# A change to a kernel

A Trainium2 kernel in raw Bass. Each change is traced through the code before it is run; then its result is given, and at the end why.

## The inputs

From the reference program:

~~~python
kernel_name = 'mk_decoder_preln_d1_seqx_r4_2f26c4'
~~~

The reference program's inputs, by name, type and shape:

~~~text
x: float32 [1, 2048, 256]
ctx_1024: float32 [1, 1601, 256]
L0_attn_W_qkv: float32 [256, 768]
L0_attn_b_qkv: float32 [768]
L0_attn_ln_w: float32 [256]
L0_attn_ln_b: float32 [256]
L0_xattn_Wq: float32 [256, 256]
L0_xattn_bq: float32 [256]
L0_xattn_Wk: float32 [256, 256]
L0_xattn_bk: float32 [256]
L0_xattn_Wv: float32 [256, 256]
L0_xattn_bv: float32 [256]
L0_xattn_Wo: float32 [256, 256]
L0_xattn_bo: float32 [256]
L0_ffn_Wq: float32 [256, 256]
L0_ffn_bq: float32 [256]
L0_ffn_Wk: float32 [256, 256]
L0_ffn_bk: float32 [256]
L0_ffn_Wv: float32 [256, 256]
L0_ffn_bv: float32 [256]
L0_ffn_Wo: float32 [256, 256]
L0_ffn_bo: float32 [256]
L0_ffn_router_w: float32 [256, 1]
L0_ffn_router_b: float32 [1]
L0_ffn_W1: float32 [4, 256, 1024]
L0_ffn_b1: float32 [4, 1024]
L0_ffn_W2: float32 [4, 1024, 256]
L0_ffn_b2: float32 [4, 256]
L0_ffn_ln1_g: float32 [256]
L0_ffn_ln1_b: float32 [256]
L0_ffn_ln2_g: float32 [256]
L0_ffn_ln2_b: float32 [256]
~~~

## The kernel

This version passes the check below. Parts that the changes do not touch are left out, as marked.

~~~python
import concourse.bass as bass
from concourse import mybir
from contextlib import ExitStack
def decoder_layer_kernel(nc, io, out):
    fp32, fp16, i32 = mybir.dt.float32, mybir.dt.float16, mybir.dt.int32
    ALU = mybir.AluOpType
    ACT = mybir.ActivationFunctionType
    AX = mybir.AxisListType
    P = 128
    T, C = io["x"].shape[1:]
    S_CTX = io["ctx_1024"].shape[1]
    NT = T // P
    KC = C // P
    GRP = 4
    NG = NT // GRP
    QG = GRP * P
    EPS = 1e-5
    SPAN = 64
    BAND_SCALE = 1.0 / float((C * SPAN) ** 0.5)
    H, D = 16, C // 16
    SLOT = 64
    MROW = 3 * D
    NCT = -(-S_CTX // P)
    CTX_LAST = S_CTX - (NCT - 1) * P
    ctx = ExitStack()
    with ctx:
        def sb(name, shape, dt=fp32):
            return ctx.enter_context(nc.sbuf_tensor(name, shape, dt))
        def sems(*names):
            return {n: ctx.enter_context(nc.semaphore(n)) for n in names}
        x_sb = sb("x_sb", [P, NT, C])
        src_sb = sb("src_sb", [P, NT, C])
# ... lines 33 to 36 left out
        p_arena = sb("p_arena", [P, 4 * 1024])
# ... lines 38 to 42 left out
        ROWS = ["xattn_bq", "xattn_bk", "xattn_bv", "xattn_bo", "ffn_bq", "ffn_bk", "ffn_bv", "ffn_bo",
                "ffn_router_w", "ffn_ln1_g", "ffn_ln1_b", "ffn_ln2_g", "ffn_ln2_b"]
        rows = sb("rows", [P, len(ROWS), C])
        def row(name, n=1):
            i = ROWS.index(name)
            return rows[:, i:i + n, :].rearrange("p n c -> p (n c)")
# ... lines 49 to 55 left out
        E, F = io["L0_ffn_W1"].shape[0], io["L0_ffn_W1"].shape[2]
        FC = F // P
# ... lines 58 to 60 left out
        def carve(arena, at, *shape):
            n = 1
            for k in shape:
                n *= k
            v = arena[:, at:at + n]
            if len(shape) == 2:
                v = v.rearrange("p (a b) -> p a b", b=shape[1])
            if len(shape) == 3:
                v = v.rearrange("p (a b c) -> p a b c", b=shape[1], c=shape[2])
            return v
# ... lines 71 to 79 left out
        xin = carve(p_arena, 0, 2, C)
        xT = carve(p_arena, 512, 2, KC, P)
        s_pair = [ctx.enter_context(nc.psum_tensor(f"s_pair{i}", [P, 1024], fp32)) for i in range(2)]
        singles = [ctx.enter_context(nc.psum_tensor(f"bank{i}", [P, 512], fp32)) for i in range(4, 8)]
        def bank(i):
            return s_pair[i // 2][:, (i % 2) * 512:(i % 2 + 1) * 512] if i < 4 else singles[i - 4][:, :]
# ... lines 86 to 91 left out
        def ticks(eng, n, depth, tick, head=GRP, unroll=GRP):
            loops = (n - head) // unroll
            for t in range(head):
                tick(t, t % unroll)
            with eng.Fori(head // unroll, head // unroll + loops) as g:
                for r in range(unroll):
                    tick(g * unroll + r, r)
            for t in range(head + loops * unroll, n + depth):
                tick(t, t % unroll)
        def tile_at(t, stage, n):
            if isinstance(t, int) and not 0 <= t - stage < n:
                return None
            return t - stage
        def some(t, least=1):
            return not isinstance(t, int) or t >= least
        block = ctx.enter_context(nc.Block())
        def norm_aggr(dve, ring, steps):
            dve.bn_aggr(mean_var[:, ring, :], stat6[:, ring, :]).then_inc(steps, 1)
        def norm_root(act, ring, steps, count, roots):
            act.wait_ge(steps, count + 2)
            act.activation(rstd[:, ring:ring + 1], mean_var[:, ring, 1:2], ACT.Sqrt, bias=eps_col[:, :]).then_inc(roots, 1)
        def norm_apply(dve, i, ring, source, dest, steps, count, roots):
            dve.wait_ge(roots, i + 1)
            dve.reciprocal(rstd[:, ring:ring + 1], rstd[:, ring:ring + 1]).then_inc(steps, 1)
            dve.wait_ge(steps, count + 3)
            dve.tensor_scalar(dest, source, mean_var[:, ring, 0:1], rstd[:, ring:ring + 1],
                              ALU.subtract, ALU.mult).then_inc(steps, 1)
# ... lines 119 to 122 left out
            def tick(t, r):
                if (i := tile_at(t, 3, NT)) is not None:
                    pe.wait_ge(s["band_st"], i + 1)
                    if some(i):
                        pe.wait_ge(s["band_out"], 5 * i)
                    q, prev = (r - 3) % 4, (r - 4) % 4
                    pe.matmul(bank(7)[:, 0:C], band_st[:, q % 2, 0:P], band_v[:, q, :], start=True, stop=False)
                    pe.matmul(bank(7)[:, 0:C], band_st[:, q % 2, P:2 * P], band_v[:, prev, :],
                              start=False, stop=True).then_inc(s["band_av"], 1)
                if (i := tile_at(t, 2, NT)) is not None:
                    pe.wait_ge(s["band_qkv"], 2 * i + 2)
                    if some(i):
                        pe.wait_ge(s["band_st"], i)
                    q, prev = (r - 2) % 4, (r - 3) % 4
                    for part, keys in ((0, q), (1, prev)):
                        for k in range(KC):
                            last = pe.matmul(bank(6)[:, part * P:(part + 1) * P], band_qk[:, keys, KC + k, :],
                                             band_qk[:, q, k, :], start=k == 0, stop=k == KC - 1)
                    last.then_inc(s["band_s"], 1)
                if (i := tile_at(t, 1, NT)) is not None:
                    pe.wait_ge(s["band_xT"], i + 1)
                    if some(i - 1):
                        pe.wait_ge(s["band_qkv"], 2 * (i - 1))
                    q = (r - 1) % 2
                    for f in range(4):
                        for k in range(KC):
                            pe.matmul(bank(2 + q)[:, f * P:(f + 1) * P], w_band[:, k, f * P:(f + 1) * P], xT[:, q, k, :],
                                      start=k == 0, stop=k == KC - 1)
                    for k in range(KC):
                        last = pe.matmul(bank(4 + q)[:, 0:C], xT[:, q, k, :], w_band[:, k, 2 * C:3 * C],
                                         start=k == 0, stop=k == KC - 1)
                    last.then_inc(s["band_qkv_ps"], 1)
                if (i := tile_at(t, 0, NT)) is not None:
                    pe.wait_ge(s["band_ln"], 4 * i + 4)
                    if some(i - 1):
                        pe.wait_ge(s["band_xT"], i - 1)
                    q = r % 2
                    for k in range(KC):
                        last = pe.transpose(bank(q)[:, k * P:(k + 1) * P], xin[:, q, k * P:(k + 1) * P], ident[:, :])
                    last.then_inc(s["band_xT_ps"], 1)
            ticks(pe, NT, 3, tick)
        def band_scalar(act):
            act.wait_ge(s["const"], 1)
            def tick(t, r):
                if (i := tile_at(t, 3, NT)) is not None:
                    norm_root(act, 2 + (r - 3) % 2, s["band_out"], 5 * i, s["band_root"])
                if (i := tile_at(t, 0, NT)) is not None:
                    norm_root(act, r % 2, s["band_ln"], 4 * i, s["band_ln_root"])
                    act.wait_ge(s["band_xT_ps"], i + 1)
                    if some(i - 1):
                        act.wait_ge(s["band_qkv_ps"], i - 1)
                    act.activation(xT[:, r % 2, :, :], bank(r % 2)[:, 0:C].rearrange("p (k t) -> p k t", k=KC),
                                   ACT.Copy).then_inc(s["band_xT"], 1)
            ticks(act, NT, 3, tick)
        def band_vector(dve):
# ... lines 178 to 180 left out
            def tick(t, r):
                if isinstance(t, int) and t == GRP - 1:
                    dve.wait_ge(s["ld_x"], 16)
                o = bank(7)[:, 0:C]
                q3 = (r - 3) % 2
                if (i := tile_at(t, 3, NT)) is not None:
                    dve.wait_ge(s["band_av"], i + 1)
                    dve.bn_stats(stat6[:, 2 + q3, :], o).then_inc(s["band_out"], 1)
                if (i := tile_at(t, 0, NT)) is not None:
                    dve.bn_stats(stat6[:, r % 2, :], x_sb[:, i, :]).then_inc(s["band_ln"], 1)
                    dve.wait_ge(s["band_ln"], 4 * i + 1)
                if (i := tile_at(t, 3, NT)) is not None:
                    dve.wait_ge(s["band_out"], 5 * i + 1)
                if (i := tile_at(t, 2, NT)) is not None:
                    dve.wait_ge(s["band_s"], i + 1)
                    if some(i - 1):
                        dve.wait_ge(s["band_av"], i - 1)
                    dve.tensor_tensor(band_st[:, (r - 2) % 2, :], bank(6)[:, 0:2 * P], band_mask[:, :],
                                      ALU.mult).then_inc(s["band_st"], 1)
                if tile_at(t, 3, NT) is not None:
                    norm_aggr(dve, 2 + q3, s["band_out"])
                if tile_at(t, 0, NT) is not None:
                    norm_aggr(dve, r % 2, s["band_ln"])
                if (i := tile_at(t, 3, NT)) is not None:
                    dve.wait_ge(s["band_out"], 5 * i + 2)
                    ring, c = 2 + q3, 5 * i
                    dve.scalar_tensor_tensor(band_tmp[:, q3, :], o, mean_var[:, ring, 0:1], band_rows[:, 1, :],
                                             ALU.subtract, ALU.mult).then_inc(s["band_out"], 1)
                    dve.wait_ge(s["band_root"], i + 1)
                    dve.reciprocal(rstd[:, ring:ring + 1], rstd[:, ring:ring + 1]).then_inc(s["band_out"], 1)
                    dve.wait_ge(s["band_out"], c + 4)
                    dve.wait_ge(s["band_xb"], i + 1)
                    dve.scalar_tensor_tensor(x_sb[:, i, :], band_tmp[:, q3, :], rstd[:, ring:ring + 1], x_sb[:, i, :],
                                             ALU.mult, ALU.add).then_inc(s["band_out"], 1)
                if (i := tile_at(t, 0, NT)) is not None:
                    if some(i - 1):
                        dve.wait_ge(s["band_xT_ps"], i - 1)
                    norm_apply(dve, i, r % 2, x_sb[:, i, :], xin[:, r % 2, :], s["band_ln"], 4 * i, s["band_ln_root"])
                if (i := tile_at(t, 1, NT)) is not None:
                    q = (r - 1) % 4
                    dve.wait_ge(s["band_qkv_ps"], i + 1)
                    dve.tensor_tensor(band_qk[:, q, :, :], bank(2 + q % 2).rearrange("p (f t) -> p f t", f=4),
                                      bqk_col[:, :].unsqueeze(2).broadcast_to([P, 4, P]), ALU.add).then_inc(s["band_qkv"], 1)
                    dve.tensor_tensor(band_v[:, q, :], bank(4 + q % 2)[:, 0:C], band_rows[:, 0, :],
                                      ALU.add).then_inc(s["band_qkv"], 1)
            ticks(dve, NT, 3, tick)
        def band_gpsimd(pool):
            pool.wait_ge(s["ld_band"], 16 * 5)
            def tick(t, r):
                if (i := tile_at(t, 1, NT)) is not None:
                    pool.wait_ge(s["band_ln"], 4 * i + 4)
                    pool.tensor_tensor(x_sb[:, i, :], x_sb[:, i, :], band_rows[:, 2, :], ALU.add).then_inc(s["band_xb"], 1)
            ticks(pool, NT, 1, tick)
        def weights_tensor(pe):
# ... lines 235 to 243 left out
        def weights_scalar(act):
            for w, dest in enumerate((w_xq[:, :, :], w_xkv[:, :, 0:C], w_xkv[:, :, C:2 * C], w_xo[:, :, :])):
                act.wait_ge(s["xw_ps"], w + 1)
                act.activation(dest, bank(w).rearrange("p (k n) -> p k n", k=KC), ACT.Copy).then_inc(s["xw"], 1)
        HEAD = 6
        qk32 = carve(p_arena, 1024, 2, 2 * C)
# ... lines 250 to 252 left out
        aT = carve(p_arena, 3584, 2, KC, P)
        class Stage:
            def __init__(self, name, tiles, weights, width, bias, has_q, has_kv, front=None, loaded=None, beside=False):
# ... lines 256 to 258 left out
                self.s = {n: ctx.enter_context(nc.semaphore(f"{name}_{n}")) for n in (
# ... lines 260 to 264 left out
            def rows(self, t):
                return CTX_LAST if self.loaded and isinstance(t, int) and t == NCT - 1 else P
        def stage_tensor(pe, st):
            z, f, n = st.s, st.f, st.tiles
            def tick(t, r):
                if (i := tile_at(t, f + 2, n)) is not None:
                    q, m = (r - f - 2) % 2, st.rows(i)
                    pe.wait_ge(z["xT"], i + 1)
                    if some(i - 1):
                        pe.wait_ge(z["split"], i - 1)
                    for at in range(0, st.width, 512):
                        w = min(512, st.width - at)
                        dest = bank(st.proj_banks[q]) if at == 0 else bank(5 + 2 * q)
                        for k in range(KC):
                            last = pe.matmul(dest[0:m, 0:w], st.xT[:, q, k, 0:m], st.weights[:, k, at:at + w],
                                             start=k == 0, stop=k == KC - 1)
                    last.then_inc(z["proj"], 1)
                if (i := tile_at(t, f + 1, n)) is not None:
                    q, m = (r - f - 1) % 2, st.rows(i)
                    if st.loaded:
                        pe.wait_ge(z[f"in{q}"], 16 * half(i, r - f - 1) + 16)
                    else:
                        pe.wait_ge(z["ln"], 4 * i + 4)
                    if some(i):
                        pe.wait_ge(z["xT"], i)
                    for k in range(KC):
                        last = pe.transpose(bank(st.xT_bank)[:, k * P:k * P + m], st.xin[0:m, q, k * P:(k + 1) * P], ident[0:m, 0:m])
                    last.then_inc(z["xT_ps"], 1)
                if st.front and (i := tile_at(t, 1, n)) is not None:
                    pe.wait_ge(z["aT"], i + 1)
                    if some(i):
                        pe.wait_ge(z["res"], i)
                    for k in range(KC):
                        last = pe.matmul(bank(1)[:, 0:C], aT[:, (r - 1) % 2, k, :], st.front[:, k, :],
                                         start=k == 0, stop=k == KC - 1)
                    last.then_inc(z["o_ps"], 1)
                if st.front and (i := tile_at(t, 0, n)) is not None:
                    pe.wait_ge(z["at"], i + 1)
                    if some(i):
                        pe.wait_ge(z["aT"], i)
                    for k in range(KC):
                        last = pe.transpose(bank(0)[:, k * P:(k + 1) * P], at_in[:, r % 2, k * P:(k + 1) * P], ident[:, :])
                    last.then_inc(z["aT_ps"], 1)
                if st.has_kv and (i := tile_at(t, f + 3, n)) is not None:
                    q, m = (r - f - 3) % 2, st.rows(i)
                    pe.wait_ge(z["split"], i + 1)
                    pe.wait_ge(z["copy"], i + 1)
                    if some(i):
                        pe.wait_ge(z["kop"], i)
                    for pair in range(H // 2):
                        last = pe.transpose(bank(6).bitcast(fp16)[:, pair * P:pair * P + m],
                                            k_tok[0:m, q, 2 * pair:2 * pair + 2, :].rearrange("p h s -> p (h s)"),
                                            ident16[0:m, 0:m])
                    last.then_inc(z["kT"], 1)
            return tick
        def stage_scalar(act, st):
            z, f, n = st.s, st.f, st.tiles
            def tick(t, r):
                if (i := tile_at(t, f + 1, n)) is not None:
                    q, m = (r - f - 1) % 2, st.rows(i)
                    act.wait_ge(z["xT_ps"], i + 1)
                    if some(i - 1):
                        act.wait_ge(z["proj"], i - 1)
                    act.activation(st.xT[:, q, :, 0:m], bank(st.xT_bank)[:, 0:C].rearrange("p (k t) -> p k t", k=KC)[:, :, 0:m],
                                   ACT.Copy).then_inc(z["xT"], 1)
                if st.front and (i := tile_at(t, f + 1, n)) is not None:
                    act.activation(src_sb[:, i, :], st.xin[:, (r - f - 1) % 2, :], ACT.Copy).then_inc(z["kept"], 1)
                if st.front and (i := tile_at(t, 0, n)) is not None:
                    act.wait_ge(z["aT_ps"], i + 1)
                    if some(i - 1):
                        act.wait_ge(z["o_ps"], i - 1)
                    act.activation(aT[:, r % 2, :, :], bank(0)[:, 0:C].rearrange("p (k t) -> p k t", k=KC),
                                   ACT.Copy).then_inc(z["aT"], 1)
                if (i := tile_at(t, f + 2, n)) is not None:
                    q, m = (r - f - 2) % 2, st.rows(i)
                    act.wait_ge(z["hi"], i + 1)
                    if st.has_q:
                        last = act.activation(q_tok[0:m, i, :, D:2 * D], q_tok[0:m, i, :, 0:D], ACT.Copy)
                    if st.has_kv:
                        last = act.activation(k_tok[0:m, q, :, 2 * D:3 * D], k_tok[0:m, q, :, 0:D], ACT.Copy)
                    last.then_inc(z["copy"], 1)
                if not st.loaded and (i := tile_at(t, f, n)) is not None:
                    norm_root(act, (r - f) % 2, z["ln"], 4 * i, z["root"])
                if st.has_kv and (i := tile_at(t, f + 3, n)) is not None:
                    m = st.rows(i)
                    act.wait_ge(z["kT"], i + 1)
                    act.activation(k_op[:, :, bass.ds(i * P, m)],
                                   bank(6).bitcast(fp16).rearrange("p (h t) -> p h t", t=P)[:, :, 0:m],
                                   ACT.Copy).then_inc(z["kop"], 1)
            return tick
        def stage_vector(dve, st):
# ... lines 356 to 358 left out
            def tick(t, r):
                i, b = tile_at(t, f + 2, n), None if st.loaded else tile_at(t, f, n)
                if i is not None:
                    q, m = (r - f - 2) % 2, st.rows(i)
                    dve.wait_ge(z["proj"], i + 1)
                    dve.tensor_tensor(st.qk[0:m, q, 0:first], bank(st.proj_banks[q])[0:m, 0:first], row(st.bias, first // C)[0:m, :],
                                      ALU.add).then_inc(z["sum"], 1)
                if st.front and b is not None:
                    dve.wait_ge(z["o_ps"], b + 1)
                    dve.wait_ge(z["res_bias"], b + 1)
                    dve.tensor_tensor(x_sb[:, b, :], bank(1)[:, 0:C], x_sb[:, b, :], ALU.add).then_inc(z["res"], 1)
                    dve.wait_ge(z["res"], b + 1)
                if i is not None and st.has_kv:
                    v_ps = bank(5 + 2 * q)[0:m, 0:C] if first == 2 * C else bank(st.proj_banks[q])[0:m, C:2 * C]
                    dve.tensor_tensor(v_aug[0:m, i, :, 0:D], v_ps.rearrange("p (h d) -> p h d", h=H),
                                      row(st.bias, 3)[0:m, first:first + C].rearrange("p (h d) -> p h d", h=H)
                                      if st.has_q else row(st.bias, 2)[0:m, C:2 * C].rearrange("p (h d) -> p h d", h=H),
                                      ALU.add)
                if b is not None:
                    dve.bn_stats(stat6[:, (r - f) % 2, :], x_sb[:, b, :]).then_inc(z["ln"], 1)
                    dve.wait_ge(z["ln"], 4 * b + 1)
                if i is not None:
                    dve.wait_ge(z["sum"], i + 1)
                    parts = []
                    if st.has_q:
                        parts.append((q_tok[0:m, i, :, :], 2 * D, st.qk[0:m, q, 0:C].rearrange("p (h d) -> p h d", h=H)))
                    if st.has_kv:
                        if some(i - 1):
                            dve.wait_ge(z["kT"], i - 1)
                        parts.append((k_tok[0:m, q, :, :], D, st.qk[0:m, q, ck:ck + C].rearrange("p (h d) -> p h d", h=H)))
                    for op, _, full in parts:
                        last = dve.tensor_copy(op[:, :, 0:D], full)
                    last.then_inc(z["hi"], 1)
                    dve.wait_ge(z["hi"], i + 1)
                    for op, lo, full in parts:
                        last = dve.tensor_tensor(op[:, :, lo:lo + D], full, op[:, :, 0:D], ALU.subtract)
                    last.then_inc(z["split"], 1)
                if not st.loaded and (i := tile_at(t, f, n)) is not None:
                    norm_aggr(dve, (r - f) % 2, z["ln"])
                    if some(i - 1):
                        dve.wait_ge(z["xT_ps"], i - 1)
                        if st.front:
                            dve.wait_ge(z["kept"], i - 1)
                    norm_apply(dve, i, (r - f) % 2, x_sb[:, i, :], st.xin[:, (r - f) % 2, :], z["ln"], 4 * i, z["root"])
            return tick
        def stage_gpsimd(pool, st):
            z, f, n = st.s, st.f, st.tiles
            def tick(t, r):
                if st.front and (i := tile_at(t, 0, n)) is not None:
                    if some(i - 1):
                        pool.wait_ge(z["aT_ps"], i - 1)
                    pool.tensor_tensor(x_sb[:, i, :], x_sb[:, i, :], row("xattn_bo"), ALU.add).then_inc(z["res_bias"], 1)
                    pool.tensor_copy(at_in[:, r % 2, :], attn_tok[:, i, :]).then_inc(z["at"], 1)
            ticks(pool, n, f + 3, tick, HEAD, 2)
        def half(i, r):
            return i // 2 if isinstance(i, int) else (i - r % 2) // 2
        def stage_sync(sp, st):
            z, n = st.s, st.tiles
            def tick(t, r):
                m = st.rows(t)
                if some(t - 1):
                    sp.wait_ge(z["xT_ps"], t - 1)
                sp.dma_start(xin[0:m, r % 2, :], st.loaded[bass.ds(t * P, m), :]).then_inc(z[f"in{r % 2}"], 16)
            ticks(sp, n, 0, tick, HEAD, 2)
        ctx_kv = Stage("ctx", NCT, w_xkv, 2 * C, "xattn_bk", has_q=False, has_kv=True, loaded=io["ctx_1024"][0])
        cross_q = Stage("xq", NT, w_xq, C, "xattn_bq", has_q=True, has_kv=False, beside=True)
        self_qkv = Stage("self", NT, w_fqkv, 3 * C, "ffn_bq", has_q=True, has_kv=True, front=w_xo)
        def run_stage(eng, tick_of, st):
            ticks(eng, st.tiles, st.f + 3, tick_of(eng, st), HEAD, 2)
        def run_beside(eng, tick_of, a, b):
            tick_a, tick_b = tick_of(eng, a), tick_of(eng, b)
            def tick(t, r):
                tick_a(t, r)
                tick_b(t, r)
            ticks(eng, a.tiles, b.tiles - a.tiles + 3, tick, HEAD, 2)
        JOBS = NG * H // 2
        AHEAD = 8
        UNITS = 16
        SCALE = float(D) ** -0.5
# ... lines 438 to 446 left out
        class Attention:
            def __init__(self, name, keys):
# ... lines 449 to 452 left out
                self.s = {n: ctx.enter_context(nc.semaphore(f"{name}_{n}")) for n in (
# ... lines 454 to 457 left out
            def builds_at(self, h):
                return {1: ("qa", 2 * h + 3), self.first_ends + 1: ("qb", 2 * h + 2),
                        self.first_ends + 3: ("qa", 2 * h + 4), self.second_ends + 1: ("qb", 2 * h + 3)}
            def maxima_at(self, h, kt, quarter=None):
                first, last = (4 * kt, 4 * kt + 4) if quarter is None else (4 * kt + quarter, 4 * kt + quarter + 1)
                total = 2 * 2 * UNITS
                return [(2 * h + 2 + i // (2 * UNITS), i // 2 % UNITS, i % 2)
                        for i in range(AHEAD + total * first // (4 * self.n), AHEAD + total * last // (4 * self.n))]
            def unit_at(self, h, kt, head):
                return 4 * (self.n * h + kt) + head
        def max_bank_of(r, u, j):
            return max_bank[(2 * UNITS * r + 2 * u + j) % 3]
        def build_count(kind, n):
            if isinstance(n, int) and (kind, n) in (("qa", 0), ("qb", JOBS - 1)):
                return 1 if n == 0 else 2 * JOBS
            return 2 * n if kind == "qa" else 2 * n + 3
        def exists(n):
            return not isinstance(n, int) or n < JOBS
        def steps(eng, step):
            step(0, 0)
            with eng.Fori(0, NG - 1) as g:
                for h in range(1, 4):
                    step(g, h)
                step(g + 1, 0)
            for h in range(1, 4):
                last = step(NG - 1, h)
            return last
        def before(g, h):
            return (g, h - 1) if h else None if isinstance(g, int) and g == 0 else (g - 1, 3)
        FIRST_BUILDS = [("qa", 0), ("qa", 1), ("qb", 0), ("qa", 2), ("qb", 1)]
        def attention_tensor(pe, at):
            z = at.s
            def build(kind, g, r):
                n, pair, tile0 = 8 * g + r, r % 8, 4 * g + 4 * (r // 8)
                if kind == "qb":
                    pe.wait_ge(z["job"], n + 1)
                for q in range(GRP):
                    last = pe.matmul(misc[:, q * P:(q + 1) * P], q_op[:, tile0 + q, pair * P:(pair + 1) * P], ident16[:, :],
                                     start=True, stop=True)
                last.then_inc(z["q_ps"], 1)
# ... lines 498 to 530 left out
            def turn_sums(g, h):
                pe.wait_ge(z["o_sb"], 4 * g + h + 1)
                for q in range(GRP):
                    last = pe.transpose(misc[:, q * P:(q + 1) * P], o_sb[:, q * P:(q + 1) * P], ident[:, :])
                last.then_inc(z["oT"], 1)
# ... lines 536 to 577 left out
        def attention_scalar(act, at):
            z = at.s
            def read_build(kind, g, r):
                act.wait_ge(z["q_ps"], build_count(kind, 8 * g + r))
                if kind == "qa":
                    for j in range(2):
                        rows = slice(SLOT * j, SLOT * (j + 1))
                        last = act.activation(q_max[j][rows, r % 2, :], misc[rows, :], ACT.Copy)
                else:
                    last = act.activation(q_exp[:, (r // 2) % 2, r % 2, :], misc, ACT.Copy)
                last.then_inc(z["q_op"], 1)
            def read_sums(g, h):
                act.wait_ge(z["pv"], at.n * (4 * g + h + 1))
                act.activation(o_sb[:, :], o_bank, ACT.Copy).then_inc(z["o_sb"], 1)
            for kind, r in FIRST_BUILDS:
                read_build(kind, 0, r)
            def step(g, h):
                it, last_step = 4 * g + h, before(g, h)
                for kt, m in at.tiles:
                    for head in range(4):
                        k = at.unit_at(h, kt, head)
                        act.wait_ge(z["score"], 4 * at.n * 4 * g + k + 1)
                        if head == 0 and (kt >= 2 or last_step):
                            act.wait_ge(z["pv"], at.n * it + kt - 1)
                        act.activation(prob[0:m, k % 8, :], score_bank[k % 3][0:m, :], ACT.Exp, scale=SCALE).then_inc(z["exp"], 1)
                    if kt in at.builds_at(h):
                        kind, r = at.builds_at(h)[kt]
                        if exists(8 * g + r):
                            read_build(kind, g, r)
                    if kt == 0 and last_step:
                        read_sums(*last_step)
            steps(act, step)
            read_sums(NG - 1, 3)
        def attention_vector(dve, at):
            z = at.s
            dve.memset(rden[:, :], 1.0).then_inc(z["out"], 1)
            def maxima(g, r, u, j):
                n, (_, width) = 8 * g + r, at.chunks[u % 4]
                dve.wait_ge(z["max_ps"], 2 * (UNITS * n + u) + j + 1)
                dve.tensor_reduce(neg_max[:, r % 2, u // 4, j, u % 4:u % 4 + 1], max_bank_of(r, u, j)[:, 0:width], AX.X, ALU.max,
                                  negate=True).then_inc(z["max"], 1)
                if u == UNITS - 1 and j == 1:
                    dve.wait_ge(z["max"], 2 * UNITS * (n + 1))
                    dve.tensor_reduce(q_tok[:, bass.ds(4 * g + 4 * (r // 8), GRP), 2 * (r % 8):2 * (r % 8) + 2, MROW],
                                      neg_max[:, r % 2, :, :, :], AX.X, ALU.min).then_inc(z["job"], 1)
            def result(g, h):
                it = 4 * g + h
                sums = misc.rearrange("p (q h d) -> p q h d", q=GRP, h=4)
                dve.wait_ge(z["oT"], it + 1)
                dve.reciprocal(rden[:, :].rearrange("p (q h) -> p q h", h=4), sums[:, :, :, D]).then_inc(z["recip"], 1)
                dve.wait_ge(z["recip"], it + 1)
                dve.tensor_tensor(attn_tok[:, bass.ds(4 * g, GRP), h * 4 * D:(h + 1) * 4 * D].rearrange("p q (h d) -> p q h d", h=4),
                                  sums[:, :, :, 0:D],
                                  rden[:, :].rearrange("p (q h) -> p q h", h=4).unsqueeze(3).broadcast_to([P, GRP, 4, D]),
                                  ALU.mult).then_inc(z["out"], 1)
            for r in range(3):
                for u in range(UNITS if r < 2 else AHEAD // 2):
                    for j in range(2):
                        maxima(0, r, u, j)
            def step(g, h):
                last_step = before(g, h)
                for kt, _ in at.tiles:
                    for r, u, j in at.maxima_at(h, kt):
                        if exists(8 * g + r):
                            maxima(g, r, u, j)
                    if kt == 2 and last_step:
                        result(*last_step)
            steps(dve, step)
            result(NG - 1, 3)
        cross = Attention("cross", S_CTX)
        selfa = Attention("selfa", T)
        post = sems(*("post_" + n for n in ("at", "bias", "aT_ps", "aT", "o_ps", "ln", "root", "norm", "apply", "product", "key")))
        post_sum = band_tmp
        product = xin[:, 0, :]
        key = carve(p_arena, 1024, NT)
        def post_gpsimd(pool):
            pool.wait_ge(selfa.s["out"], 4 * NG + 1)
            def tick(t, r):
                if (i := tile_at(t, 0, NT)) is not None:
                    if some(i - 1):
                        pool.wait_ge(post["post_aT_ps"], i - 1)
                    pool.tensor_tensor(src_sb[:, i, :], src_sb[:, i, :], row("ffn_bo"), ALU.add).then_inc(post["post_bias"], 1)
                    pool.tensor_copy(at_in[:, r % 2, :], attn_tok[:, i, :]).then_inc(post["post_at"], 1)
            ticks(pool, NT, 2, tick, HEAD, 2)
        def post_tensor(pe):
            z = post
            def tick(t, r):
                if (i := tile_at(t, 0, NT)) is not None:
                    pe.wait_ge(z["post_at"], i + 1)
                    if some(i):
                        pe.wait_ge(z["post_aT"], i)
                    for k in range(KC):
                        last = pe.transpose(bank(0)[:, k * P:(k + 1) * P], at_in[:, r % 2, k * P:(k + 1) * P], ident[:, :])
                    last.then_inc(z["post_aT_ps"], 1)
                if (i := tile_at(t, 1, NT)) is not None:
                    pe.wait_ge(z["post_aT"], i + 1)
                    if some(i - 1):
                        pe.wait_ge(z["post_ln"], 3 * (i - 1) - 2)
                    for k in range(KC):
                        last = pe.matmul(bank(1 + (r - 1) % 2)[:, 0:C], aT[:, (r - 1) % 2, k, :], w_fo[:, k, :], start=k == 0, stop=k == KC - 1)
                    last.then_inc(z["post_o_ps"], 1)
            ticks(pe, NT, 2, tick, HEAD, 2)
        def post_scalar(act):
            z = post
            def tick(t, r):
                if (i := tile_at(t, 0, NT)) is not None:
                    act.wait_ge(z["post_aT_ps"], i + 1)
                    if some(i - 1):
                        act.wait_ge(z["post_o_ps"], i - 1)
                    act.activation(aT[:, r % 2, :, :], bank(0)[:, 0:C].rearrange("p (k t) -> p k t", k=KC),
                                   ACT.Copy).then_inc(z["post_aT"], 1)
                if (i := tile_at(t, 1, NT)) is not None:
                    q = (r - 1) % 2
                    act.wait_ge(z["post_ln"], 3 * i + 3)
                    act.activation(rstd[:, q:q + 1], mean_var[:, q, 1:2], ACT.Sqrt, bias=eps_col[:, :]).then_inc(z["post_root"], 1)
            ticks(act, NT, 2, tick, HEAD, 2)
        def post_vector(dve):
            z = post
            def tick(t, r):
                i, b = tile_at(t, 1, NT), tile_at(t, 2, NT)
                q, p = (r - 1) % 2, (r - 2) % 2
                if i is not None:
                    if some(i - 1):
                        dve.wait_ge(z["post_norm"], i - 1)
                    dve.wait_ge(z["post_o_ps"], i + 1)
                    dve.wait_ge(z["post_bias"], i + 1)
                    dve.tensor_tensor(post_sum[:, q, :], bank(1 + q)[:, 0:C], src_sb[:, i, :], ALU.add).then_inc(z["post_ln"], 1)
                if b is not None:
                    dve.wait_ge(z["post_root"], b + 1)
                    dve.reciprocal(rstd[:, p:p + 1], rstd[:, p:p + 1]).then_inc(z["post_apply"], 1)
                    dve.scalar_tensor_tensor(post_sum[:, p, :], post_sum[:, p, :], mean_var[:, p, 0:1], row("ffn_ln1_g"),
                                             ALU.subtract, ALU.mult).then_inc(z["post_apply"], 1)
                if i is not None:
                    dve.wait_ge(z["post_ln"], 3 * i + 1)
                    dve.bn_stats(stat6[:, q, :], post_sum[:, q, :]).then_inc(z["post_ln"], 1)
                if b is not None:
                    dve.wait_ge(z["post_apply"], 2 * b + 2)
                    dve.scalar_tensor_tensor(src_sb[:, b, :], post_sum[:, p, :], rstd[:, p:p + 1], row("ffn_ln1_b"),
                                             ALU.mult, ALU.add).then_inc(z["post_norm"], 1)
                    if i is not None:
                        dve.wait_ge(z["post_ln"], 3 * i + 2)
                    if some(b):
                        dve.wait_ge(z["post_key"], b)
                    dve.wait_ge(z["post_norm"], b + 1)
                    dve.tensor_tensor(product, src_sb[:, b, :], row("ffn_router_w"), ALU.mult).then_inc(z["post_product"], 1)
                elif i is not None:
                    dve.wait_ge(z["post_ln"], 3 * i + 2)
                if i is not None:
                    dve.bn_aggr(mean_var[:, q, :], stat6[:, q, :]).then_inc(z["post_ln"], 1)
                if b is not None:
                    dve.wait_ge(z["post_product"], b + 1)
                    dve.tensor_reduce(key[:, bass.ds(b, 1)], product, AX.X, ALU.add).then_inc(z["post_key"], 1)
            ticks(dve, NT, 2, tick, HEAD, 2)
        moe = sems(*("moe_" + n for n in ("weights", "consts", "const_f", "route", "rank_ps", "count_ps", "token_ps",
                                          "rows_stored", "in0", "in1", "res0", "res1", "xT_ps", "xT", "w1", "w2", "b1", "h_ps", "relu",
                                          "y_ps", "kept", "apply", "stored0", "stored1", "ln", "root", "xb")))
        NS = NT + E - 1
        x_rows = nc.dram_tensor("x_rows", [T, C], fp32).ap()
        res_rows = nc.dram_tensor("res_rows", [T, C], fp32).ap()
        w1_sb = k_op[:, :, :].rearrange("p a b -> p (a b)").bitcast(fp32)
        w2_sb = v_aug[:, :, :, :].rearrange("p t h d -> p (t h d)")
        WIDE = KC * F
        w1_use = carve(q_arena, 0, KC, F)
        w2_use = carve(q_arena, WIDE, FC, C)
        hidden = carve(q_arena, 2 * WIDE, 2, FC, P)
        xs_in = carve(q_arena, 2 * WIDE + 2 * F, 2, C)
        xsT = carve(q_arena, 2 * WIDE + 2 * F + 2 * C, 2, KC, P)
        y_out = carve(q_arena, 2 * WIDE + 2 * F + 4 * C, 2, C)
        b2_rows = w_fqkv[:, :, :].rearrange("p k n -> p (k n)")[:, 0:E * C]
        x_kept = carve(q_arena, 2 * WIDE + 2 * F + 6 * C, 2, C)
# ... lines 748 to 750 left out
        def small(*shape):
            n = 1
            for k in shape:
                n *= k
            cut[0] += n
            return carve(p_arena, cut[0] - n, *shape)
# ... lines 757 to 762 left out
        after, slot_f = small(NS, E), small(NS)
# ... lines 764 to 774 left out
        def moe_sync(sp):
            z = moe
            def by_tile(rows):
                return rows.rearrange("(t p) c -> p t c", p=P)
# ... lines 779 to 786 left out
            for g in range(NG):
                sp.wait_ge(post["post_norm"], GRP * (g + 1))
                sp.dma_start(by_tile(x_rows)[:, GRP * g:GRP * (g + 1), :], src_sb[:, GRP * g:GRP * (g + 1), :]).then_inc(z["moe_rows_stored"], 16)
            sp.wait_ge(z["moe_stored0"], 16 * (NS - NS // 2))
            sp.wait_ge(z["moe_stored1"], 16 * (NS // 2))
        def moe_constants(pool):
# ... lines 793 to 798 left out
            pool.affine_select(out=before_token, in_=before_token, compare_op=ALU.is_ge, fill=0.0, base=-1,
                               pattern=[[1, P]], channel_multiplier=-1).then_inc(z["moe_consts"], 1)
            pool.wait_ge(self_qkv.s["ln"], 4 * NT)
            pool.tensor_tensor(x_sb[:, :, :], x_sb[:, :, :], row("ffn_ln2_b").unsqueeze(1).broadcast_to([P, NT, C]),
                               ALU.add).then_inc(moe["moe_xb"], 1)
        def moe_gpsimd(pool):
            z = moe
# ... lines 806 to 841 left out
            def tick(t, r):
                if (i := tile_at(t, 2, NS)) is not None:
                    q = (r - 2) % 2
                    pe.wait_ge(z["moe_xT"], i + 1)
                    pe.wait_ge(z["moe_w1"], i + 1)
                    if some(i - 1):
                        pe.wait_ge(z["moe_relu"], FC * (i - 1))
                    for c in range(FC):
                        for k in range(KC):
                            last = pe.matmul(bank(2 * q + c // 4)[:, (c % 4) * P:(c % 4 + 1) * P], w1_use[:, k, c * P:(c + 1) * P],
                                             xsT[:, q, k, :], start=k == 0, stop=k == KC - 1)
                        last.then_inc(z["moe_h_ps"], 1)
                if (i := tile_at(t, 1, NS)) is not None:
                    q = (r - 1) % 2
                    pe.wait_ge(z[f"moe_in{q}"], 16 * half(i, r - 1) + 16)
                    if some(i - 1):
                        pe.wait_ge(z["moe_xT"], i - 1)
                    for k in range(KC):
                        last = pe.transpose(bank(4 + 3 * q)[:, k * P:(k + 1) * P], xs_in[:, q, k * P:(k + 1) * P], ident[:, :])
                    last.then_inc(z["moe_xT_ps"], 1)
                if (i := tile_at(t, 3, NS)) is not None:
                    q = (r - 3) % 2
                    pe.wait_ge(z["moe_relu"], FC * (i + 1))
                    pe.wait_ge(z["moe_w2"], i + 1)
                    if some(i - 1):
                        pe.wait_ge(z["moe_ln"], 3 * (i - 1) - 2)
                    for c in range(FC):
                        last = pe.matmul(bank(5 + q)[:, 0:C], hidden[:, q, c, :], w2_use[:, c, :], start=c == 0, stop=c == FC - 1)
                    last.then_inc(z["moe_y_ps"], 1)
            ticks(pe, NS, 3, tick, HEAD, 2)
        def moe_scalar(act):
            z = moe
            act.wait_ge(z["moe_weights"], 16 * 3)
            act.wait_ge(s["ld_small"], 16 * 2)
            act.wait_ge(z["moe_route"], ROUTED)
            def tick(t, r):
                if (i := tile_at(t, 1, NS)) is not None:
                    e = act.value_load(slot_expert[0:1, bass.ds(i, 1)], min_val=0, max_val=E - 1)
                if (i := tile_at(t, 2, NS)) is not None:
                    q = (r - 2) % 2
                    act.wait_ge(z["moe_b1"], i + 1)
                    for c in range(FC):
                        if c % 4 == 0:
                            act.wait_ge(z["moe_h_ps"], FC * i + c + 4)
                        act.activation(hidden[:, q, c, :], bank(2 * q + c // 4)[:, (c % 4) * P:(c % 4 + 1) * P], ACT.Relu,
                                       bias=b1_use[:, c:c + 1]).then_inc(z["moe_relu"], 1)
                if (i := tile_at(t, 1, NS)) is not None:
                    act.activation(w1_use.rearrange("p k f -> p (k f)"), w1_sb[:, bass.ds(e * WIDE, WIDE)], ACT.Copy).then_inc(z["moe_w1"], 1)
                    if some(i):
                        act.wait_ge(z["moe_relu"], FC * i)
                    act.activation(b1_use[:, :], b1_col[:, :, :].rearrange("p e c -> p (e c)")[:, bass.ds(e * FC, FC)],
                                   ACT.Copy).then_inc(z["moe_b1"], 1)
                if (i := tile_at(t, 3, NS)) is not None:
                    q = (r - 3) % 2
                    act.wait_ge(z["moe_ln"], 3 * i + 3)
                    act.activation(rstd[:, q:q + 1], mean_var[:, q, 1:2], ACT.Sqrt, bias=eps_col[:, :]).then_inc(z["moe_root"], 1)
            ticks(act, NS, 3, tick, HEAD, 2)
        ROUTED, CHOSEN, ONE_HOT = 35, 9, 26
        def moe_vector(dve):
# ... lines 901 to 960 left out
            dve.wait_ge(z["moe_route"], 23 + E)
            dve.tensor_reduce(slot_f, after[:, :, 1:E], AX.X, ALU.add).then_inc(z["moe_route"], 1)
            dve.wait_ge(z["moe_route"], 24 + E)
            dve.tensor_copy(slot_expert, slot_f).then_inc(z["moe_route"], 1)
            dve.wait_ge(z["moe_token_ps"], 1)
            dve.tensor_scalar(empty, token_ps, 0.0, float(T + 1), ALU.is_equal, ALU.mult).then_inc(z["moe_route"], 1)
            dve.wait_ge(z["moe_route"], 26 + E)
            dve.tensor_tensor(token_f, token_ps, empty, ALU.add).then_inc(z["moe_route"], 1)
            dve.wait_ge(z["moe_route"], 27 + E)
            dve.tensor_scalar(gather_f, token_f, -1.0, float(T - 1), ALU.add, ALU.min).then_inc(z["moe_route"], 1)
            dve.tensor_scalar(token_f, token_f, -1.0, None, ALU.add).then_inc(z["moe_route"], 1)
            dve.wait_ge(z["moe_route"], 28 + E)
            dve.tensor_copy(gather_row, gather_f).then_inc(z["moe_route"], 1)
# ... lines 974 to 977 left out
            def tick(t, r):
                expert_of = {}
                for stage in (1, 2):
                    if (i := tile_at(t, stage, NS)) is not None:
                        expert_of[stage] = dve.value_load(slot_expert[0:1, bass.ds(i, 1)], min_val=0, max_val=E - 1)
                if (i := tile_at(t, 1, NS)) is not None:
                    dve.wait_ge(z["moe_xT_ps"], i + 1)
                    dve.tensor_copy(xsT[:, (r - 1) % 2, :, :], bank(4 + 3 * ((r - 1) % 2))[:, 0:C].rearrange("p (k t) -> p k t", k=KC)).then_inc(z["moe_xT"], 1)
                if (i := tile_at(t, 4, NS)) is not None:
                    q = r % 2
                    dve.wait_ge(z["moe_root"], i + 1)
                    dve.reciprocal(rstd[:, q:q + 1], rstd[:, q:q + 1]).then_inc(z["moe_apply"], 1)
                    dve.scalar_tensor_tensor(y_out[:, q, :], y_out[:, q, :], mean_var[:, q, 0:1], row("ffn_ln2_g"),
                                             ALU.subtract, ALU.mult).then_inc(z["moe_apply"], 1)
                    dve.wait_ge(z["moe_apply"], 3 * i + 2)
                    dve.wait_ge(z[f"moe_res{q}"], 16 * half(i, r) + 16)
                    dve.scalar_tensor_tensor(y_out[:, q, :], y_out[:, q, :], rstd[:, q:q + 1], res_in[:, q, :],
                                             ALU.mult, ALU.add).then_inc(z["moe_apply"], 1)
                if (i := tile_at(t, 3, NS)) is not None:
                    q = (r - 3) % 2
                    dve.wait_ge(z["moe_y_ps"], i + 1)
                    dve.wait_ge(z["moe_kept"], i + 1)
                    if some(i - 1):
                        dve.wait_ge(z[f"moe_stored{q}"], 16 * half(i - 2, r - 3) + 16)
                    dve.tensor_tensor(y_out[:, q, :], bank(5 + q)[:, 0:C], x_kept[:, q, :], ALU.add).then_inc(z["moe_ln"], 1)
                    dve.wait_ge(z["moe_ln"], 3 * i + 1)
                    dve.bn_stats(stat6[:, q, :], y_out[:, q, :]).then_inc(z["moe_ln"], 1)
                    dve.wait_ge(z["moe_ln"], 3 * i + 2)
                if (b := tile_at(t, 1, NS)) is not None:
                    dve.tensor_tensor(x_kept[:, (r - 1) % 2, :], xs_in[:, (r - 1) % 2, :], b2_rows[:, bass.ds(expert_of[1] * C, C)],
                                      ALU.add).then_inc(z["moe_kept"], 1)
                if i is not None:
                    dve.bn_aggr(mean_var[:, q, :], stat6[:, q, :]).then_inc(z["moe_ln"], 1)
                if (i := tile_at(t, 2, NS)) is not None:
                    dve.tensor_copy(w2_use.rearrange("p c n -> p (c n)"), w2_sb[:, bass.ds(expert_of[2] * WIDE, WIDE)]).then_inc(z["moe_w2"], 1)
            ticks(dve, NS, 4, tick, HEAD, 2)
        @block.sync
        def _(sp):
# ... lines 1016 to 1025 left out
            for n in ROWS:
                v = io["L0_" + n]
                v = v.rearrange("c o -> (c o)") if len(v.shape) == 2 else v
                sp.dma_start(row(n), v.partition_broadcast(P)).then_inc(s["ld_rows"], 16)
            sp.dma_start(b1_col[:, :, :], io["L0_ffn_b1"].rearrange("e (c p) -> p e c", p=P),
                         allow_slow_non_contiguous=True).then_inc(s["ld_small"], 16)
# ... lines 1032 to 1097 left out
            pe.wait_ge(s["k_const"], 8)
            pe.wait_ge(s["ld_fw"], 16 * 4)
            run_stage(pe, stage_tensor, self_qkv)
            pe.wait_ge(self_qkv.s["split"], NT)
            pe.wait_ge(self_qkv.s["copy"], NT)
            pe.wait_ge(self_qkv.s["kop"], NT)
            pe.wait_ge(s["q_const"], 4)
            attention_tensor(pe, selfa)
            pe.wait_ge(selfa.s["out"], 4 * NG + 1)
            post_tensor(pe)
            moe_tensor(pe)
        @block.scalar
        def _(act):
            band_scalar(act)
            weights_scalar(act)
            run_beside(act, stage_scalar, ctx_kv, cross_q)
            attention_scalar(act, cross)
            run_stage(act, stage_scalar, self_qkv)
            attention_scalar(act, selfa)
            post_scalar(act)
            moe_scalar(act)
        @block.vector
        def _(dve):
            band_vector(dve)
            dve.wait_ge(s["ld_rows"], 16 * len(ROWS))
            dve.wait_ge(s["xw_ps"], 4)
            run_beside(dve, stage_vector, ctx_kv, cross_q)
            attention_vector(dve, cross)
            run_stage(dve, stage_vector, self_qkv)
            attention_vector(dve, selfa)
            post_vector(dve)
            moe_vector(dve)
_NAMES = ["x", "ctx_1024"] + ["L0_attn_" + n for n in ("W_qkv", "b_qkv", "ln_w", "ln_b")] + \
    ["L0_xattn_" + n for n in ("Wq", "bq", "Wk", "bk", "Wv", "bv", "Wo", "bo")] + \
    ["L0_ffn_" + n for n in ("Wq", "bq", "Wk", "bk", "Wv", "bv", "Wo", "bo", "router_w", "router_b",
                             "W1", "b1", "W2", "b2", "ln1_g", "ln1_b", "ln2_g", "ln2_b")]
def kernel(**inputs):
# ... lines 1135 to 1140 left out
    for name in _NAMES:
        a = _np.ascontiguousarray(inputs[name])
        arrays[f"in_{name}"] = a
        io[name] = nc.dram_tensor(f"in_{name}", a.shape, _mybir.dt.from_np(a.dtype), kind="ExternalInput").ap()
    x = arrays["in_x"]
    out = nc.dram_tensor("out_x", x.shape, _mybir.dt.from_np(x.dtype), kind="ExternalOutput").ap()
# ... lines 1147 to 1150 left out
~~~

## The check

Each version is built for the chip and then run in the instruction-level simulator with its race detector on. The run must end, and the outputs must be finite and agree with the reference within bounds. A version can fail by a data race, a semaphore race, a deadlock, NaN or inf, wrong values, a read of memory that it has not written, or a refusal by the build. The simulator fills memory that was never written with NaN and refuses most reads of bytes that still belong to an earlier tile.

## Change 1, to the kernel above

~~~diff
--- before.py
+++ after.py
@@ -327,8 +327,6 @@
                         act.wait_ge(z["proj"], i - 1)
                     act.activation(st.xT[:, q, :, 0:m], bank(st.xT_bank)[:, 0:C].rearrange("p (k t) -> p k t", k=KC)[:, :, 0:m],
                                    ACT.Copy).then_inc(z["xT"], 1)
-                if st.front and (i := tile_at(t, f + 1, n)) is not None:
-                    act.activation(src_sb[:, i, :], st.xin[:, (r - f - 1) % 2, :], ACT.Copy).then_inc(z["kept"], 1)
                 if st.front and (i := tile_at(t, 0, n)) is not None:
                     act.wait_ge(z["aT_ps"], i + 1)
                     if some(i - 1):
@@ -409,6 +407,9 @@
                         pool.wait_ge(z["aT_ps"], i - 1)
                     pool.tensor_tensor(x_sb[:, i, :], x_sb[:, i, :], row("xattn_bo"), ALU.add).then_inc(z["res_bias"], 1)
                     pool.tensor_copy(at_in[:, r % 2, :], attn_tok[:, i, :]).then_inc(z["at"], 1)
+                if st.front and (i := tile_at(t, f + 1, n)) is not None:
+                    pool.wait_ge(z["ln"], 4 * i + 4)
+                    pool.tensor_tensor(src_sb[:, i, :], st.xin[:, (r - f - 1) % 2, :], row("ffn_bo"), ALU.add).then_inc(z["kept"], 1)
             ticks(pool, n, f + 3, tick, HEAD, 2)
         def half(i, r):
             return i // 2 if isinstance(i, int) else (i - r % 2) // 2
@@ -646,9 +647,9 @@
             result(NG - 1, 3)
         cross = Attention("cross", S_CTX)
         selfa = Attention("selfa", T)
-        post = sems(*("post_" + n for n in ("at", "bias", "aT_ps", "aT", "o_ps", "ln", "root", "norm", "apply", "product", "key")))
+        post = sems(*("post_" + n for n in ("at", "aT_ps", "aT", "o_ps", "ln", "root", "norm", "apply", "product", "key")))
         post_sum = band_tmp
-        product = xin[:, 0, :]
+        product = xin
         key = carve(p_arena, 1024, NT)
         def post_gpsimd(pool):
             pool.wait_ge(selfa.s["out"], 4 * NG + 1)
@@ -656,8 +657,12 @@
                 if (i := tile_at(t, 0, NT)) is not None:
                     if some(i - 1):
                         pool.wait_ge(post["post_aT_ps"], i - 1)
-                    pool.tensor_tensor(src_sb[:, i, :], src_sb[:, i, :], row("ffn_bo"), ALU.add).then_inc(post["post_bias"], 1)
                     pool.tensor_copy(at_in[:, r % 2, :], attn_tok[:, i, :]).then_inc(post["post_at"], 1)
+                if (i := tile_at(t, 2, NT)) is not None:
+                    pool.wait_ge(post["post_norm"], i + 1)
+                    if some(i - 1):
+                        pool.wait_ge(post["post_key"], i - 1)
+                    pool.tensor_tensor(product[:, (r - 2) % 2, :], src_sb[:, i, :], row("ffn_router_w"), ALU.mult).then_inc(post["post_product"], 1)
             ticks(pool, NT, 2, tick, HEAD, 2)
         def post_tensor(pe):
             z = post
@@ -690,7 +695,11 @@
                     q = (r - 1) % 2
                     act.wait_ge(z["post_ln"], 3 * i + 3)
                     act.activation(rstd[:, q:q + 1], mean_var[:, q, 1:2], ACT.Sqrt, bias=eps_col[:, :]).then_inc(z["post_root"], 1)
-            ticks(act, NT, 2, tick, HEAD, 2)
+                if (i := tile_at(t, 3, NT)) is not None:
+                    act.wait_ge(z["post_product"], i + 1)
+                    act.activation(product[:, (r - 3) % 2, :], product[:, (r - 3) % 2, :], ACT.Copy,
+                                   accum_out=key[:, bass.ds(i, 1)]).then_inc(z["post_key"], 1)
+            ticks(act, NT, 3, tick, HEAD, 2)
         def post_vector(dve):
             z = post
             def tick(t, r):
@@ -700,7 +709,6 @@
                     if some(i - 1):
                         dve.wait_ge(z["post_norm"], i - 1)
                     dve.wait_ge(z["post_o_ps"], i + 1)
-                    dve.wait_ge(z["post_bias"], i + 1)
                     dve.tensor_tensor(post_sum[:, q, :], bank(1 + q)[:, 0:C], src_sb[:, i, :], ALU.add).then_inc(z["post_ln"], 1)
                 if b is not None:
                     dve.wait_ge(z["post_root"], b + 1)
@@ -711,22 +719,15 @@
                     dve.wait_ge(z["post_ln"], 3 * i + 1)
                     dve.bn_stats(stat6[:, q, :], post_sum[:, q, :]).then_inc(z["post_ln"], 1)
                 if b is not None:
+                    if i is not None:
+                        dve.wait_ge(z["post_ln"], 3 * i + 2)
                     dve.wait_ge(z["post_apply"], 2 * b + 2)
                     dve.scalar_tensor_tensor(src_sb[:, b, :], post_sum[:, p, :], rstd[:, p:p + 1], row("ffn_ln1_b"),
                                              ALU.mult, ALU.add).then_inc(z["post_norm"], 1)
-                    if i is not None:
-                        dve.wait_ge(z["post_ln"], 3 * i + 2)
-                    if some(b):
-                        dve.wait_ge(z["post_key"], b)
-                    dve.wait_ge(z["post_norm"], b + 1)
-                    dve.tensor_tensor(product, src_sb[:, b, :], row("ffn_router_w"), ALU.mult).then_inc(z["post_product"], 1)
                 elif i is not None:
                     dve.wait_ge(z["post_ln"], 3 * i + 2)
                 if i is not None:
                     dve.bn_aggr(mean_var[:, q, :], stat6[:, q, :]).then_inc(z["post_ln"], 1)
-                if b is not None:
-                    dve.wait_ge(z["post_product"], b + 1)
-                    dve.tensor_reduce(key[:, bass.ds(b, 1)], product, AX.X, ALU.add).then_inc(z["post_key"], 1)
             ticks(dve, NT, 2, tick, HEAD, 2)
         moe = sems(*("moe_" + n for n in ("weights", "consts", "const_f", "route", "rank_ps", "count_ps", "token_ps",
                                           "rows_stored", "in0", "in1", "res0", "res1", "xT_ps", "xT", "w1", "w2", "b1", "h_ps", "relu",
@@ -1113,6 +1114,7 @@
             run_beside(act, stage_scalar, ctx_kv, cross_q)
             attention_scalar(act, cross)
             run_stage(act, stage_scalar, self_qkv)
+            act.wait_ge(self_qkv.s["kept"], NT)
             attention_scalar(act, selfa)
             post_scalar(act)
             moe_scalar(act)
~~~

### Trace

1. The hunks in order.
- stage_scalar: the copy `src_sb[:, i, :] <- st.xin` with `kept` +1 leaves ScalarE.
- stage_gpsimd: GpSimd waits `z["ln"], 4 * i + 4` and writes `src_sb = st.xin + row("ffn_bo")`, `kept` +1.
- Semaphore `post_bias` is dropped, and `product` becomes both slots of `xin` (p_arena words 0 to 511).
- post_gpsimd: the bias add goes. A stage 2 multiply into `product[:, (r - 2) % 2, :]` comes, with waits on `post_norm` and `post_key`, and `post_product` +1.
- post_scalar: depth 2 becomes 3, with a Copy over `product` and `accum_out=key[:, bass.ds(i, 1)]`, `post_key` +1.
- post_vector: the `post_bias` wait goes, the `post_ln` 3i+2 wait moves up, and the product multiply, the reduce and their waits go.
- Scalar block: `act.wait_ge(self_qkv.s["kept"], NT)` before attention on self.

2. Is `ln >= 4i+4` the end of tile i's write to xin? Per tile VectorE adds one for bn_stats, one for bn_aggr, one for reciprocal and one for the `tensor_scalar` whose destination is `st.xin`. Tile 0 ends at 4, tile 5 at 24, the last at 4*NT. The count is full only after the write. Slots agree: the writer uses `(r - f) % 2` at tick i+f, the reader `(r - f - 1) % 2` at tick i+f+1, both i % 2. GpSimd's `ticks(pool, n, f + 3, ...)` runs far enough for stage f+1 to reach NT-1, and `f` is unpacked there.

3. Can norm_apply overwrite a slot still being read? Before tile i it waits `xT_ps >= i-1` and `kept >= i-1`. For tile 2, kept >= 1 means that GpSimd finished tile 0, the same slot. For tile NT-1, kept >= NT-2 covers tile NT-3. Only GpSimd now raises `kept`, so no mixed increments meet the wait.

4. Does GpSimd's wait close a cycle in the self stage? At tick t it issues `res_bias` and `at` for tile t, then waits on ln for tile t-f-1. VectorE makes that at its tick t-1 and needs from GpSimd `res_bias` of tile t-1-f and `kept >= t-f-2`, which GpSimd gave by tick t-2. It also needs `o_ps`, which descends from `at` of an earlier tick. Every edge goes to an earlier tick, or to an earlier line of the same tick. No cycle.

5. Could the attention overwrite xin while GpSimd still reads it? ScalarE formerly did the reading, and before its writes to `prob` it waits on `q_ps` and `score`, which TensorE raises only after waiting for ScalarE's later `copy` increments. The carve of `prob` is left out. The added `act.wait_ge(self_qkv.s["kept"], NT)` stands before any ScalarE write of the self attention, and `neg_max` and `o_sb` follow ScalarE's products. The wait needs all NT tiles, which step 4 shows will arrive.

6. Who orders the new src_sb bytes before VectorE's add, now that the `post_bias` wait is gone? `post_o_ps >= i+1` comes from TensorE after `post_aT >= i+1`, raised by ScalarE after it passed kept >= NT. So all src_sb writes have finished. The value is the same: xin plus ffn_bo, added once. VectorE waited `ld_rows` for all ROWS before its first `ln` of this stage, so the `ffn_bo` row is ordered for GpSimd through `ln`; `ffn_router_w` likewise through `post_norm`.

7. The post product ring. Tile i uses slot i % 2 on GpSimd, and `(r - 3) % 2` at tick i+3 is also i % 2. HEAD 6 is even, so loop trips keep the parity. Tile 2 waits `post_key >= 1`: ScalarE has finished tile 0. Tile NT-1 waits NT-2, covering NT-3. `post_norm >= i+1` covers the src_sb write of tile i. ScalarE waits `post_product >= i+1`. Depth 3 reaches t = NT+2, so i = NT-1 gets its key. In the loop t starts at 6, so i starts at 3 and no negative index arises.

8. A cycle in post? GpSimd at tick t issues `post_at` for tile t before its wait on `post_norm >= t-1`. VectorE gives that at its tick t, needing `post_root` of tile t-2 (ScalarE tick t-1) and, before it, `post_o_ps` for tile t-1. TensorE tick t first transposes tile t, whose `post_at` GpSimd already issued, and needs `post_aT >= t` from ScalarE tick t-1. ScalarE tick t-1 ends with `post_product` for tile t-4, GpSimd tick t-2. At t=6: the key wait is for tile 2, product made at tick 4. All edges descend. At the end, ScalarE tick NT+2 waits product NT, which GpSimd tick NT+1 gives.

9. Waits lost with the VectorE block. `post_norm >= b+1` went, yet the next-but-one write of a post_sum slot still has `post_norm >= i-1`: at i=2 it needs one finished apply, tile 0, which is the slot's last reader. The same wait precedes aggr of tile i, which lets ScalarE rewrite rstd of that slot. mean_var is read before `post_apply >= 2b+2`, which stays. bn_aggr still has `post_ln >= 3i+2` in both branches.

10. Neighbours in memory. `product` ends at word 511, xT begins at 512, and key sits at 1024. The carves of at_in and the start of `cut` are left out, so their distance from words 256 to 511 is not shown; the printed carves leave that slot to xin alone.

11. Is the ScalarE instruction legal? Input and output are fp32 SBUF [P, C], in place element by element, with a [P, 1] accumulator. The Trainium skill says ScalarE ACTIVATE can give an accumulator output that sums fp32 results along the free dimension. Copy leaves each product unchanged, so key is the row sum, differing only in rounding order. GpSimd's multiplies touch SBUF only, in matching [P, C] shapes.

12. Who reads key next? moe_vector's first lines are left out. VectorE formerly wrote key with a `post_key` increment, and a consumer has that same counter, still ending at NT. Whether the wait is there is not shown; the verdict does not rest on it.

13. Weighing. No printed line gives a missing order, a cycle or a lost value. The riskiest new access is VectorE's read of GpSimd's src_sb without `post_bias`, closed by `act.wait_ge(self_qkv.s["kept"], NT)` through `post_aT` and `post_o_ps`. The remainder is the unseen key consumer and the accumulator's handling by the builder. The forecast is a pass.

Verdict before the run: it passes the check (chance of passing: 82 in 100).

### Result

The version passed the check.

## Why change 1 passed

A near version failed with a data race:

~~~text
RaceCondition: Single-core race (core 0)
WRITE(p_arena) without proper synchronization with prior op READ(p_arena) which is Pool instruction #90, but this WRITE is only synchronized with Pool instructions through #89.
Prior Instruction I-338 :  PL TensorTensor wait:S[self_ln]>=60 out=[dt.float32@src_sb_set+3584:[[4096, 128], [1, 256]]] in=[dt.float32@p_arena_set:[[4096, 128], [1, 256]], dt.float32@rows_set+1792:[[3328, 128], [1, 256]]] op=AluOpType.add  update:S[self_kept]++1
[cut]
~~~

From that version to this one:

~~~diff
--- before.py
+++ after.py
@@ -1115,4 +1115,5 @@
             attention_scalar(act, cross)
             run_stage(act, stage_scalar, self_qkv)
+            act.wait_ge(self_qkv.s["kept"], NT)
             attention_scalar(act, selfa)
             post_scalar(act)
~~~

The easiest place to break was the end of the self stage, where GpSimd now reads `st.xin`. VectorE's reuse of a slot is covered by `dve.wait_ge(z["kept"], i - 1)`, but its last such wait, at tile 15, asks only for 14, so tiles 0 to 13. Tiles 14 and 15 have no later xin write to hold back.

The near version lacked only `act.wait_ge(self_qkv.s["kept"], NT)`. Its message names the read in I-338: wait `self_ln` >= 60 = 4*14+4, output offset 3584 = 14*256, so tile 14, slot 0 of `xin` in p_arena. The conflicting p_arena write was synchronized only through Pool #89, one short of #90. The writer's engine is cut from the message; likely it is a ScalarE write of the self attention, or one that depends on it. The carve is not printed.

With the added line ScalarE starts that attention only after all 16 reads are counted. Before change 1 the copy into `src_sb` ran on ScalarE itself, ahead of its last `copy` increment, which TensorE waits for before the attention and passes back to ScalarE through `q_ps` and `score`. The rule, from the message: a write over bytes that another engine reads must be synchronized with that engine's instructions through that read, by a wait on its increment or on a later one that covers it.

On a chip. No chip run of this version is shown, and a pass in the simulator leaves that open.

The trace in hindsight. The forecast was right. Step 5 decided it: it asked whether attention could overwrite `xin` during the GpSimd read and closed that with the `kept` wait, the very line whose absence raced. Step 13 misplaces the weight: "The riskiest new access is VectorE's read of GpSimd's src_sb"; the pair that failed without the line was a p_arena write against GpSimd's read of `xin`. The counts in steps 2, 3, 4, 7, 8 and 9 recount correctly. Step 12 left open whether the unprinted consumer of `key` waits, and step 10 how far the unprinted carves lie from `product`; the pass settles both for the checker, along with the builder's acceptance of `accum_out`.

To carry over. When a read moves to another engine, check what next overwrites the buffer after the loop: ring waits cover all but the last tiles, and waits on the old engine's later increments no longer cover those.
